# A change to a kernel

A Trainium2 kernel in Tile. Each change is traced through the code before it is run; then its result is given, and at the end why.

## The inputs

From the reference program:

~~~python
kernel_name = 'mk_prb_d4_jaxref_r8_74c107'
~~~

The reference program's inputs, by name, type and shape:

~~~text
L0_attn_x: float32 [16, 256, 128]
L0_attn_W_qkv: float32 [384, 128]
L0_attn_b_qkv: float32 [384]
L0_ffn_Wr: float32 [128, 8]
L0_ffn_W1: float32 [8, 128, 512]
L0_ffn_W2: float32 [8, 512, 128]
L1_attn_log_lambda_raw: float32 [128]
L1_attn_Wb: float32 [128, 128]
L1_attn_bb: float32 [128]
L1_attn_Wc: float32 [128, 128]
L1_attn_bc: float32 [128]
L1_attn_gamma: float32 [128]
L1_attn_beta: float32 [128]
L1_ffn_router_W: float32 [128, 15]
L1_ffn_router_b: float32 [15]
L1_ffn_sW1: float32 [128, 128]
L1_ffn_sb1: float32 [128]
L1_ffn_sW2: float32 [128, 128]
L1_ffn_sb2: float32 [128]
L1_ffn_eW1: float32 [15, 128, 128]
L1_ffn_eb1: float32 [15, 128]
L1_ffn_eW2: float32 [15, 128, 128]
L1_ffn_eb2: float32 [15, 128]
L2_attn_Wq: float32 [128, 128]
L2_attn_Wk: float32 [128, 128]
L2_attn_Wv: float32 [128, 128]
L2_ffn_Wr: float32 [128, 8]
L2_ffn_br: float32 [8]
L2_ffn_W1: float32 [8, 128, 512]
L2_ffn_b1: float32 [8, 512]
L2_ffn_W2: float32 [8, 512, 128]
L2_ffn_b2: float32 [8, 128]
L3_attn_W_attn: float32 [128, 384]
L3_attn_b_attn: float32 [384]
L3_attn_W_proj: float32 [128, 128]
L3_attn_b_proj: float32 [128]
L3_ffn_w_gate: int32 [384, 128]
L3_ffn_w_up: int32 [384, 128]
L3_ffn_w_down: int32 [128, 384]
~~~

## The kernel

This version passes the check below.

~~~python
import math
from contextlib import ExitStack
import numpy as np
import concourse.bass as bass
import concourse.bacc as bacc
import concourse.tile as tile
from concourse import mybir
from concourse.bass_utils import run_bass_kernel_spmd
from concourse.masks import make_identity
from concourse._compat import with_exitstack
F32 = mybir.dt.float32
I32 = mybir.dt.int32
AF = mybir.ActivationFunctionType
ALU = mybir.AluOpType
AX = mybir.AxisListType
PSUM = bass.MemoryType.PSUM
P = 128
T = 256
H = 16
D = 8
BT = 4
BLK = BT * P
E0, FF = 8, 512
E1 = 15
HID = 384
EPS = 1e-5
NEG = -1e30
ROWS = ("b_v0", "b_c", "gamma", "beta", "b_v3", "b_proj", "b_router", "b_r2")
def row_a(m):
    return 8 * ((m + 1) % 4)
def tables(nb):
    f = np.float32
    p = np.arange(P)
    strip, inner = p // 32, p % 32
    own = np.stack([(inner // 8) == m for m in range(4)], 1).astype(f)
    first = np.stack([inner == row_a(m) for m in range(4)], 1).astype(f)
    second = np.stack([inner == row_a(m) + 1 for m in range(4)], 1).astype(f)
    scale = f(1.0 / math.sqrt(D))
    t = {}
    freqs = (f(1.0) / f(10000.0) ** (np.arange(0, D, 2, dtype=f) / f(D))).astype(f)
    ang = np.arange(T, dtype=f)[:, None] * freqs[None, :]
    pair = (p % D) // 2
    t["cos"] = np.cos(ang).astype(f)[:, pair].T
    t["sin"] = np.sin(ang).astype(f)[:, pair].T * np.where(p % 2 == 0, f(-1), f(1))[:, None]
    ang2 = np.arange(nb, dtype=f)[:, None] * freqs[None, :]
    which, sign = (p % D) % (D // 2), np.where(p % D < D // 2, f(1), f(-1))
    turn = (np.cos(ang2).astype(f)[:, which] + np.sin(ang2).astype(f)[:, which] * sign).T
    t["qmask"] = own * scale
    t["kmask"] = own
    t["qmask2"] = (turn[:, :, None] * own[:, None, :] * scale).reshape(P, nb * 4)
    t["kmask2"] = (turn[:, :, None] * own[:, None, :]).reshape(P, nb * 4)
    t["krow"] = first
    t["zero"] = np.zeros((P, 1), f)
    slope = np.stack([0.5 ** (4 * strip + m + 1) for m in range(4)], 1).astype(f)
    t["qrow3"] = second * slope
    pos = np.arange(T, dtype=f)
    t["krow3"] = (first[:, :, None] + second[:, :, None] * pos).reshape(P, 4 * T)
    tri = np.where(p[None, :] <= p[:, None], f(0), f(NEG))
    t["mask3"] = np.concatenate([tri, np.zeros((P, P), f), tri], 1)
    t["upper"] = (p[:, None] < p[None, :]).astype(f)
    t["pick8"] = np.broadcast_to(np.arange(E0, 0, -1, dtype=f), (P, E0))
    t["pick15"] = np.broadcast_to(np.arange(E1, 0, -1, dtype=f), (P, E1))
    at, n = {}, 0
    for k, v in t.items():
        at[k] = (n, n + v.shape[1])
        n += v.shape[1]
    return np.ascontiguousarray(np.concatenate(list(t.values()), 1), dtype=f), at
@with_exitstack
def four_layers(ctx: ExitStack, tc: tile.TileContext, a: dict, out: bass.AP, at: dict):
    nc = tc.nc
    V, S, G, PE = nc.vector, nc.scalar, nc.gpsimd, nc.tensor
    N = a["x"].shape[0]
    NT = N // P
    NBLK = N // BLK
    CAP = max(math.ceil(N * 2 * 1.25 / E0), 1)
    const = ctx.enter_context(tc.tile_pool(name="const", bufs=1))
    wts = ctx.enter_context(tc.tile_pool(name="wts", bufs=1))
    work = ctx.enter_context(tc.tile_pool(name="work", bufs=2))
    small = ctx.enter_context(tc.tile_pool(name="small", bufs=3))
    ps = ctx.enter_context(tc.tile_pool(name="ps", bufs=1, space=PSUM))
    def bank(tag, bufs, name):
        return ps.tile([P, BLK], F32, tag=tag, bufs=bufs, name=name)
    def mm_bank(name):
        return bank("mm", 2, name)
    def po_bank(name):
        return bank("po", 1, name)
    def tr_bank(name):
        return bank("tr", 1, name)
    xb = [const.tile([P, BT, P], F32, tag=f"x{i}", name=f"x{i}") for i in range(NBLK)]
    def load_x(i):
        nc.sync.dma_start(
            xb[i], a["x"][i * BLK : (i + 1) * BLK, :].rearrange("(t p) d -> p t d", p=P)
        )
    def load(name, shape=None, src=None, dtype=F32, tag=None):
        src = a[name] if src is None else src
        t = wts.tile(list(shape or src.shape), dtype, tag=tag or name, name=name)
        nc.sync.dma_start(t, src)
        return t
    for i in range(NBLK):
        load_x(i)
    tab = load("tables")
    def c(name):
        return tab[:, at[name][0] : at[name][1]]
    cols = load("cols")
    rows_w = a["rows"].shape[1]
    rows = load("rows", (P, rows_w), a["rows"].partition_broadcast(P))
    row = {}
    n = 0
    for name in ROWS:
        w = {"b_router": E1, "b_r2": E0}.get(name, P)
        row[name] = rows[:, n : n + w]
        n += w
    def load_moe(l):
        w1 = load(f"W1_{l}", (P, E0, FF), a[f"W1_{l}"].rearrange("e d f -> d e f"), tag="moe1")
        w2 = load(
            f"W2_{l}", (P, E0, FF // P, P), a[f"W2_{l}"].rearrange("e (c p) d -> p e c d", p=P), tag="moe2"
        )
        return w1, w2
    wr0 = load("Wr_0")
    wa0 = load("attn_0")
    moe = {0: load_moe(0)}
    wbc = load("bc_1")
    wr1 = load("router_1")
    sw = load("shared_1")
    ew1 = load("eW1", (P, E1, P), a["eW1"].rearrange("e d h -> d e h"))
    ew2 = load("eW2", (P, E1, P), a["eW2"].rearrange("e h d -> h e d"))
    eb1 = load("eb1")
    eb2 = load("eb2")
    wa2 = load("attn_2")
    wr2 = load("Wr_2")
    b1_2 = load("b1_2")
    b2_2 = load("b2_2")
    wa3 = load("attn_3")
    wproj = load("proj_3")
    ident = const.tile([P, P], F32, tag="ident", name="ident")
    make_identity(nc, ident)
    ones = const.tile([P, P], F32, tag="ones", name="ones")
    V.memset(ones, 1.0)
    eps = const.tile([P, 1], F32, tag="eps", name="eps")
    V.memset(eps, EPS)
    vaug = []
    for i in range(2):
        t = const.tile([P, BT, H, 32], F32, tag=f"vaug{i}", name=f"vaug{i}")
        G.memset(t, 0.0)
        G.memset(t[:, :, :, D : D + 1], 1.0)
        vaug.append(t)
    maxs = const.tile([P, 2, 4, P], F32, tag="maxs", name="maxs")
    G.memset(maxs, 0.0)
    def normalize(srcs, dst_of, name):
        n = len(srcs) * BT
        mv = small.tile([P, n, 2], F32, tag="mv", name=f"mv_{name}")
        for i, src in enumerate(srcs):
            st = small.tile([P, BT, 6], F32, tag="bnst", name=f"bnst_{name}_{i}")
            for t in range(BT):
                V.bn_stats(st[:, t, :], src[:, t, :])
                V.bn_aggr(mv[:, i * BT + t, :], st[:, t, :])
        sd = small.tile([P, n], F32, tag="sd", name=f"sd_{name}")
        S.activation(sd, mv[:, :, 1], AF.Sqrt, bias=eps)
        rs = small.tile([P, n], F32, tag="rstd", name=f"rstd_{name}")
        V.reciprocal(rs, sd)
        for i, src in enumerate(srcs):
            dst = dst_of(i)
            for t in range(BT):
                k = i * BT + t
                V.tensor_scalar(
                    dst[:, t, :], src[:, t, :], mv[:, k, 0:1], rs[:, k : k + 1], ALU.subtract, ALU.mult
                )
    xn, xT = {}, {}
    def pre_norm(l, blks):
        for i in blks:
            xn[i] = work.tile([P, BT, P], F32, tag="xn", bufs=4, name=f"xn{l}_{i}")
        normalize([xb[i] for i in blks], lambda k: xn[blks[k]], f"{l}_{blks[0]}")
        for i in blks:
            tr = tr_bank(f"trx{l}_{i}")
            for t in range(BT):
                PE.transpose(tr[:, t * P : (t + 1) * P], xn[i][:, t, :], ident)
            xT[i] = work.tile([P, BLK], F32, tag="xT", bufs=8, name=f"xT{l}_{i}")
            S.copy(xT[i], tr)
    def route(l, n, ne, k, logits, bias, pick, gates):
        nm = f"{l}_{n}_{nc.next_id()}"
        def wide(tag):
            return small.tile([P, n, ne], F32, tag=tag, bufs=2 if tag == "cur" else 1, name=f"{tag}_{nm}")
        def thin(tag):
            return small.tile([P, n], F32, tag=tag, bufs=2, name=f"{tag}_{nm}")
        def over(x):
            return x.unsqueeze(2).to_broadcast([P, n, ne])
        def along(x):
            return x.unsqueeze(1).to_broadcast([P, n, ne])
        lg = wide("lg")
        if bias is None:
            V.tensor_copy(lg, logits)
        else:
            V.tensor_tensor(lg, logits, along(bias), ALU.add)
        mx = thin("mx")
        V.tensor_reduce(mx, lg, AX.X, ALU.max)
        V.tensor_tensor(lg, lg, over(mx), ALU.subtract)
        S.activation(lg, lg, AF.Exp)
        sm = thin("sm")
        V.tensor_reduce(sm, lg, AX.X, ALU.add)
        rs = thin("rs")
        V.reciprocal(rs, sm)
        pr = wide("pr")
        V.tensor_tensor(pr, lg, over(rs), ALU.mult)
        cur, sel = pr, None
        for i in range(k):
            mx = thin("mx")
            V.tensor_reduce(mx, cur, AX.X, ALU.max)
            key = wide("lg")
            V.tensor_tensor(key, cur, over(mx), ALU.is_equal)
            V.tensor_tensor(key, key, along(pick), ALU.mult)
            mk = thin("mk")
            V.tensor_reduce(mk, key, AX.X, ALU.max)
            hot = wide("hot")
            V.tensor_tensor(hot, key, over(mk), ALU.is_equal)
            if i < k - 1:
                nxt = wide("cur")
                V.scalar_tensor_tensor(nxt, hot, -2.0, cur, ALU.mult, ALU.add)
                cur = nxt
            if sel is None:
                sel = wide("sel")
                V.tensor_copy(sel, hot)
            else:
                V.tensor_tensor(sel, sel, hot, ALU.add)
        V.tensor_tensor(gates, pr, sel, ALU.mult)
    def capacity(g):
        def wide(name):
            return work.tile([P, E0, NT], F32, tag="hT", bufs=6, name=name)
        def over(x):
            return x.unsqueeze(2).to_broadcast([P, E0, NT])
        def total(x, name):
            part = small.tile([P, E0], F32, tag="cap_part", name=f"part_{name}")
            V.tensor_reduce(part, x, AX.X, ALU.add)
            tot = po_bank(f"tot_{name}")
            PE.matmul(tot[:, :E0], ones, part, start=True, stop=True)
            return tot[:, :E0]
        thr = const.tile([P, E0], I32, tag="cap_thr", name="cap_thr")
        V.memset(thr, 0)
        cmp = wide("cap_cmp")
        for bit in range(29, -1, -1):
            cand = small.tile([P, E0], I32, tag="cap_cand", name=f"cand{bit}")
            V.tensor_scalar(cand, thr, 1 << bit, None, ALU.bitwise_or)
            V.tensor_tensor(cmp, g, over(cand.bitcast(F32)), ALU.is_ge)
            tot = total(cmp, f"b{bit}")
            hit = small.tile([P, E0], I32, tag="cap_hit", name=f"hit{bit}")
            V.tensor_scalar(hit, tot, float(CAP), None, ALU.is_ge)
            V.scalar_tensor_tensor(thr, hit, bit, thr, ALU.logical_shift_left, ALU.bitwise_or)
        tf = over(thr.bitcast(F32))
        above = wide("cap_above")
        V.tensor_tensor(above, g, tf, ALU.is_gt)
        V.tensor_tensor(cmp, g, tf, ALU.is_equal)
        room = const.tile([P, E0], F32, tag="cap_room", name="cap_room")
        V.tensor_scalar(room, total(above, "above"), -1.0, float(CAP), ALU.mult, ALU.add)
        flat = cmp.rearrange("p e t -> p (e t)")
        sums = po_bank("cap_sums")
        PE.matmul(sums[:, : E0 * NT], ones, flat, start=True, stop=True)
        keep = wide("cap_keep")
        V.memset(keep, 1.0)
        V.memset(keep[:, :, 0:1], 0.0)
        run = wide("cap_run")
        runf = run.rearrange("p e t -> p (e t)")
        V.tensor_tensor_scan(
            runf, keep.rearrange("p e t -> p (e t)"), sums[:, : E0 * NT], 0.0, ALU.mult, ALU.add
        )
        V.tensor_tensor(runf, runf, sums[:, : E0 * NT], ALU.subtract)
        own = po_bank("cap_own")
        PE.matmul(own[:, : E0 * NT], c("upper"), flat, start=True, stop=True)
        V.tensor_tensor(runf, runf, own[:, : E0 * NT], ALU.add)
        V.tensor_tensor(run, run, over(room), ALU.is_lt)
        V.tensor_tensor(run, run, cmp, ALU.mult)
        V.tensor_tensor(run, run, above, ALU.add)
        V.tensor_tensor(g, g, run, ALU.mult)
    def project(w, i, name):
        pq = mm_bank(name)
        PE.matmul(pq, w, xT[i], start=True, stop=True)
        return pq
    def qk_block(l, i):
        got = []
        for s in range(2):
            f = work.tile([P, BLK], F32, tag=f"qk{s}", name=f"qk{s}_{l}_{i}")
            if l == 0:
                u = work.tile([P, BLK], F32, tag="rope", bufs=1, name=f"rope{s}_{i}")
                for k, (dst, ang) in enumerate(((f, "cos"), (u, "sin"))):
                    pq = project(wa0[:, (2 * s + k) * P : (2 * s + k + 1) * P], i, f"pqk{s}{k}_{i}")
                    V.scalar_tensor_tensor(
                        dst.rearrange("p (b t) -> p b t", t=T),
                        pq.rearrange("p (b t) -> p b t", t=T),
                        cols[:, 2 * s + k : 2 * s + k + 1],
                        c(ang).unsqueeze(1).to_broadcast([P, BLK // T, T]),
                        ALU.add,
                        ALU.mult,
                    )
                G.tensor_tensor(f, f, u, ALU.add)
            else:
                w = wa2 if l == 2 else wa3
                pq = project(w[:, s * P : (s + 1) * P], i, f"pqk{s}_{l}_{i}")
                if l == 2:
                    S.copy(f, pq)
                else:
                    S.activation(f, pq, AF.Identity, bias=cols[:, 4 + s : 5 + s])
            got.append(f)
        return got
    def values(l, i):
        w = {0: wa0[:, 4 * P : 5 * P], 2: wa2[:, 2 * P : 3 * P], 3: wa3[:, 2 * P : 3 * P]}[l]
        pv = mm_bank(f"pv{l}_{i}")
        for t in range(BT):
            PE.matmul(pv[:, t * P : (t + 1) * P], xT[i][:, t * P : (t + 1) * P], w, start=True, stop=True)
        va = vaug[i % 2]
        src = pv.rearrange("p (t h d) -> p t h d", t=BT, h=H)
        dst = va[:, :, :, 0:D]
        if l == 2:
            V.tensor_copy(dst, src)
        else:
            b = row[f"b_v{l}"].rearrange("p (h d) -> p h d", d=D)
            V.tensor_tensor(dst, src, b.unsqueeze(1).to_broadcast([P, BT, H, D]), ALU.add)
        return va
    def attention(l, i):
        qf, kf = qk_block(l, i)
        va = values(l, i)
        causal = l == 3
        if causal:
            G.tensor_tensor(
                xb[i], xb[i], row["b_proj"].unsqueeze(1).to_broadcast([P, BT, P]), ALU.add
            )
        for bb in range(BLK // T):
            b = i * (BLK // T) + bb
            nm = f"{l}_{b}"
            tk = slice(bb * T, (bb + 1) * T)
            q0 = work.tile([P, 4, T], F32, tag="q0", name=f"q0_{nm}")
            ka = work.tile([P, 4, T], F32, tag="ka", name=f"ka_{nm}")
            qm = c("qmask2")[:, b * 4 : b * 4 + 4] if l == 2 else c("qmask")
            km = c("kmask2")[:, b * 4 : b * 4 + 4] if l == 2 else c("kmask")
            for m in range(4):
                qrow = c("qrow3")[:, m : m + 1] if causal else c("zero")
                G.tensor_scalar(q0[:, m, :], qf[:, tk], qm[:, m : m + 1], qrow, ALU.mult, ALU.add)
                if causal:
                    V.scalar_tensor_tensor(
                        ka[:, m, :], kf[:, tk], km[:, m : m + 1],
                        c("krow3")[:, m * T : (m + 1) * T], ALU.mult, ALU.add,
                    )
                else:
                    G.tensor_scalar(
                        ka[:, m, :], kf[:, tk], km[:, m : m + 1], c("krow")[:, m : m + 1], ALU.mult, ALU.add
                    )
            mx = maxs
            qa = work.tile([P, 4, T], F32, tag="qa", bufs=1, name=f"qa_{nm}")
            for m in range(4):
                for j in range(4):
                    st = slice(32 * j, 32 * j + 32)
                    at_col = 32 * j + row_a(m)
                    s1 = bank("s", 3, f"s1_{nm}_{m}{j}")
                    if not causal:
                        for q in range(2):
                            PE.matmul(
                                s1[:, q * T : (q + 1) * T], q0[st, m, q * P : (q + 1) * P], ka[st, m, :],
                                start=True, stop=True,
                            )
                        V.tensor_reduce(
                            mx[:, :, m, at_col], s1.rearrange("p (q k) -> p q k", q=2), AX.X, ALU.max
                        )
                    else:
                        PE.matmul(s1[:, 0:P], q0[st, m, 0:P], ka[st, m, 0:P], start=True, stop=True)
                        PE.matmul(s1[:, P : P + T], q0[st, m, P:T], ka[st, m, :], start=True, stop=True)
                        for q, (lo, hi) in enumerate(((0, P), (P, P + T))):
                            junk = work.tile([P, T], F32, tag="junk", name=f"junk_{nm}_{m}{j}{q}")
                            V.tensor_tensor_reduce(
                                junk[:, : hi - lo], s1[:, lo:hi], c("mask3")[:, lo:hi], 1.0, -3e38,
                                ALU.add, ALU.max, mx[:, q, m, at_col : at_col + 1],
                            )
                if m % 2:
                    tr = tr_bank(f"trm_{nm}_{m}")
                    for k in range(2):
                        for q in range(2):
                            PE.transpose(
                                tr[:, k * T + q * P : k * T + (q + 1) * P], mx[:, q, m - 1 + k, :], ident
                            )
                    V.tensor_tensor(
                        qa[:, m - 1 : m + 1, :].rearrange("p m t -> p (m t)"),
                        q0[:, m - 1 : m + 1, :].rearrange("p m t -> p (m t)"),
                        tr, ALU.subtract,
                    )
            y = work.tile([P, 2, P], F32, tag="y", name=f"y_{nm}")
            for m in range(4):
                pr = []
                for j in range(4):
                    st = slice(32 * j, 32 * j + 32)
                    s2 = bank("s", 3, f"s2_{nm}_{m}{j}")
                    w = P + T if causal else 2 * T
                    PE.matmul(s2[:, 0:T], ka[st, m, 0:P], qa[st, m, :], start=True, stop=True)
                    PE.matmul(
                        s2[:, T:w], ka[st, m, P:T], qa[st, m, 2 * T - w :], start=True, stop=True
                    )
                    e = work.tile([P, 2 * T], F32, tag="e", bufs=5, name=f"e_{nm}_{m}{j}")
                    S.activation(e[:, :w], s2[:, :w], AF.Exp)
                    if causal:
                        dg = e.rearrange("p (g k) -> p g k", g=2)[:, :, 0:P]
                        G.affine_select(
                            dg, dg, pattern=[[0, 2], [1, P]], compare_op=ALU.is_ge, fill=0.0,
                            base=0, channel_multiplier=-1,
                        )
                    pr.append(e)
                av = bank("av", 1, f"av_{nm}_{m}")
                for k in range(2):
                    for j in range(4):
                        w0 = P if causal and k else 0
                        PE.matmul(
                            av[32 * j : 32 * j + 32, w0:T],
                            va[:, 2 * bb + k, 4 * j + m, :],
                            pr[j][:, k * T : k * T + T - w0],
                            start=k == 0, stop=k == 1,
                        )
                avs = work.tile([P, T], F32, tag="avs", name=f"avs_{nm}_{m}")
                V.tensor_copy(avs, av[:, :T])
                tr = tr_bank(f"tra_{nm}_{m}")
                for q in range(2):
                    PE.transpose(tr[:, q * P : (q + 1) * P], avs[:, q * P : (q + 1) * P], ident)
                t4 = tr[:, :T].rearrange("p (q j d) -> p q j d", q=2, d=32)
                rc = small.tile([P, 2, 4, 1], F32, tag="rc", name=f"rc_{nm}_{m}")
                V.reciprocal(rc, t4[:, :, :, D : D + 1])
                V.tensor_tensor(
                    y.rearrange("p q (j f) -> p q j f", f=32)[:, :, :, 8 * m : 8 * m + 8],
                    t4[:, :, :, 0:D], rc.to_broadcast([P, 2, 4, D]), ALU.mult,
                )
            xs = xb[i][:, 2 * bb : 2 * bb + 2, :]
            if not causal:
                G.tensor_tensor(xs, xs, y, ALU.add)
            else:
                tr = tr_bank(f"try_{nm}")
                for q in range(2):
                    PE.transpose(tr[:, q * P : (q + 1) * P], y[:, q, :], ident)
                yT = work.tile([P, T], F32, tag="yT", name=f"yT_{nm}")
                S.copy(yT, tr[:, :T])
                po = po_bank(f"poy_{nm}")
                for q in range(2):
                    PE.matmul(po[:, q * P : (q + 1) * P], yT[:, q * P : (q + 1) * P], wproj, start=True, stop=True)
                V.tensor_tensor(xs, xs, po[:, :T].rearrange("p (q d) -> p q d", q=2), ALU.add)
    def logits_of(i, w, ne, po, at_tile):
        for t in range(BT):
            k = at_tile + t
            PE.matmul(po[:, k * ne : (k + 1) * ne], xT[i][:, t * P : (t + 1) * P], w, start=True, stop=True)
    def add_gated(i, po, gate):
        for t in range(BT):
            V.scalar_tensor_tensor(
                xb[i][:, t, :], po[:, t * P : (t + 1) * P], gate(t), xb[i][:, t, :], ALU.mult, ALU.add
            )
    def experts(l, i, w1, w2, bias, gate):
        nf = FF // P
        for e in range(E0):
            hs = []
            for f in range(nf):
                hT = work.tile([P, BLK], F32, tag="hT", bufs=6, name=f"hT{l}_{i}_{e}{f}")
                hs.append(hT)
                ph = mm_bank(f"ph{l}_{i}_{e}{f}")
                PE.matmul(ph, w1[:, e, f * P : (f + 1) * P], xT[i], start=True, stop=True)
                if bias is None:
                    S.activation(hT, ph, AF.Relu)
                else:
                    S.activation(hT, ph, AF.Relu, bias=bias[:, e * nf + f : e * nf + f + 1])
            po = po_bank(f"po{l}_{i}_{e}")
            for t in range(BT):
                for f in range(nf):
                    PE.matmul(
                        po[:, t * P : (t + 1) * P], hs[f][:, t * P : (t + 1) * P], w2[:, e, f, :],
                        start=f == 0, stop=f == nf - 1,
                    )
            add_gated(i, po, lambda t: gate(e, t))
    def gates_T(l, i, g, ne):
        tr = tr_bank(f"trg{l}_{i}")
        for t in range(BT):
            PE.transpose(tr[:ne, t * P : (t + 1) * P], g[:, t, :], ident)
        gT = work.tile([ne, BLK], F32, tag="gT", bufs=1, name=f"gT{l}_{i}")
        V.tensor_copy(gT, tr[:ne, :])
        return gT
    def add_rows(i, po):
        xf = xb[i].rearrange("p t d -> p (t d)")
        V.tensor_tensor(xf, xf, po, ALU.add)
    g0 = const.tile([P, E0, NT], F32, tag="g0", name="g0")
    lg0 = bank("av", 1, "lg0")
    for i in range(0, NBLK, 2):
        blks = list(range(i, min(i + 2, NBLK)))
        pre_norm(0, blks)
        for k in blks:
            logits_of(k, wr0, E0, lg0, k * BT)
    route(
        0, NT, E0, 2, lg0[:, : NT * E0].rearrange("p (t e) -> p t e", e=E0), None, c("pick8"),
        g0.rearrange("p e t -> p t e"),
    )
    capacity(g0)
    for i in range(NBLK):
        attention(0, i)
        experts(0, i, *moe[0], None, lambda e, t, i=i: g0[:, e, i * BT + t : i * BT + t + 1])
    lam = const.tile([P, 3], F32, tag="lam", name="lam")
    S.activation(lam[:, 0:1], cols[:, 6:7], AF.Exp, scale=-1.0)
    V.tensor_scalar(lam[:, 0:1], lam[:, 0:1], 1.0, None, ALU.add)
    V.reciprocal(lam[:, 0:1], lam[:, 0:1])
    V.tensor_scalar(lam[:, 1:2], lam[:, 0:1], -1.0, 1.0, ALU.mult, ALU.add)
    V.tensor_tensor(lam[:, 2:3], lam[:, 1:2], cols[:, 7:8], ALU.mult)
    decay = const.tile([P, BLK], F32, tag="decay", name="decay")
    V.memset(decay, 1.0)
    V.tensor_scalar(decay, decay, lam[:, 0:1], None, ALU.mult)
    V.memset(decay.rearrange("p (b t) -> p b t", t=T)[:, :, 0:1], 0.0)
    def recurrence(blks):
        zs = {}
        for i in blks:
            pb = mm_bank(f"pb_{i}")
            PE.matmul(pb, wbc[:, 0:P], xT[i], start=True, stop=True)
            v = work.tile([P, BLK], F32, tag="qk0", name=f"v1_{i}")
            S.activation(v, pb, AF.Identity, bias=lam[:, 2:3], scale=lam[:, 1:2])
            h = work.tile([P, BLK], F32, tag="qk1", name=f"h1_{i}")
            V.tensor_tensor_scan(h, decay, v, 0.0, ALU.mult, ALU.add)
            po = po_bank(f"po1_{i}")
            for t in range(BT):
                PE.matmul(
                    po[:, t * P : (t + 1) * P], h[:, t * P : (t + 1) * P], wbc[:, P : 2 * P],
                    start=True, stop=True,
                )
            z = zs[i] = work.tile([P, BT, P], F32, tag="z", bufs=2, name=f"z_{i}")
            V.tensor_tensor(z, xn[i], po.rearrange("p (t d) -> p t d", t=BT), ALU.add)
            G.tensor_tensor(z, z, row["b_c"].unsqueeze(1).to_broadcast([P, BT, P]), ALU.add)
        normalize([zs[i] for i in blks], lambda k: zs[blks[k]], f"z_{blks[0]}")
        for i in blks:
            z = zs[i]
            G.tensor_tensor(z, z, row["gamma"].unsqueeze(1).to_broadcast([P, BT, P]), ALU.mult)
            G.tensor_tensor(z, z, row["beta"].unsqueeze(1).to_broadcast([P, BT, P]), ALU.add)
            G.tensor_tensor(xb[i], xb[i], z, ALU.add)
    def experts_1(i):
        lg = po_bank(f"lg1_{i}")
        logits_of(i, wr1, E1, lg, 0)
        cw = small.tile([P, BT, E1 + 1], F32, tag="cw", name=f"cw_{i}")
        V.memset(cw[:, :, E1 : E1 + 1], 1.0)
        route(
            1, BT, E1, 3, lg[:, : BT * E1].rearrange("p (t e) -> p t e", e=E1), row["b_router"],
            c("pick15"), cw[:, :, 0:E1],
        )
        cT = gates_T(1, i, cw, E1 + 1)
        for e in range(-1, E1):
            w1 = sw[:, 0:P] if e < 0 else ew1[:, e, :]
            w2 = sw[:, P : 2 * P] if e < 0 else ew2[:, e, :]
            b1 = cols[:, 8:9] if e < 0 else eb1[:, e : e + 1]
            ph = mm_bank(f"ph1_{i}_{e}")
            PE.matmul(ph, w1, xT[i], start=True, stop=True)
            hT = work.tile([P, BLK], F32, tag="hT", bufs=6, name=f"h1T_{i}_{e}")
            S.activation(hT, ph, AF.Relu, bias=b1)
            po = po_bank(f"po1_{i}_{e}")
            for t in range(BT):
                s = slice(t * P, (t + 1) * P)
                PE.matmul(po[:, s], hT[:, s], w2, start=True, stop=e >= 0)
                if e < 0:
                    PE.matmul(po[:, s], cT[:, s], eb2, start=False, stop=True)
            if e < 0:
                add_rows(i, po)
            else:
                add_gated(i, po, lambda t: cw[:, t, e : e + 1])
    for i in range(0, NBLK, 2):
        blks = list(range(i, min(i + 2, NBLK)))
        pre_norm(1, blks)
        recurrence(blks)
        for k in blks:
            experts_1(k)
    moe[2] = load_moe(2)
    for i in range(0, NBLK, 2):
        blks = list(range(i, min(i + 2, NBLK)))
        pre_norm(2, blks)
        for k in blks:
            attention(2, k)
            lg = po_bank(f"lg2_{k}")
            logits_of(k, wr2, E0, lg, 0)
            g = small.tile([P, BT, E0], F32, tag="g2", name=f"g2_{k}")
            route(
                2, BT, E0, 1, lg[:, : BT * E0].rearrange("p (t e) -> p t e", e=E0), row["b_r2"],
                c("pick8"), g,
            )
            gT = gates_T(2, k, g, E0)
            po = po_bank(f"pb2_{k}")
            for t in range(BT):
                s = slice(t * P, (t + 1) * P)
                PE.matmul(po[:, s], gT[:, s], b2_2, start=True, stop=True)
            add_rows(k, po)
            experts(2, k, *moe[2], b1_2, lambda e, t, g=g: g[:, t, e : e + 1])
    w3i = load("ffn_3", dtype=I32, tag="eW1")
    w3 = wts.tile([P, 3, HID], F32, tag="eW2", name="w3")
    V.tensor_scalar(w3, w3i.rearrange("p (s h) -> p s h", s=3), float(np.float32(1.0 / 127.0)), None, ALU.mult)
    nh = HID // P
    def gated(i):
        hs = []
        for f in range(nh):
            s = slice(f * P, (f + 1) * P)
            pg = project(w3[:, 0, s], i, f"pg_{i}_{f}")
            g = work.tile([P, BLK], F32, tag="hT", bufs=6, name=f"g3_{i}_{f}")
            S.activation(g, pg, AF.Silu)
            pu = project(w3[:, 1, s], i, f"pu_{i}_{f}")
            h = work.tile([P, BLK], F32, tag="hT", bufs=6, name=f"h3_{i}_{f}")
            V.tensor_tensor(h, pu, g, ALU.mult)
            hs.append(h)
        po = po_bank(f"po3_{i}")
        for t in range(BT):
            s = slice(t * P, (t + 1) * P)
            for f in range(nh):
                PE.matmul(po[:, s], hs[f][:, s], w3[:, 2, f * P : (f + 1) * P], start=f == 0, stop=f == nh - 1)
        add_rows(i, po)
    for i in range(0, NBLK, 2):
        blks = list(range(i, min(i + 2, NBLK)))
        pre_norm(3, blks)
        for k in blks:
            attention(3, k)
            gated(k)
            nc.sync.dma_start(
                out[k * BLK : (k + 1) * BLK, :].rearrange("(t p) d -> p t d", p=P), xb[k]
            )
def layout(i):
    cat, asc = np.concatenate, np.ascontiguousarray
    nb = i["L0_attn_x"].shape[0]
    swap = np.arange(P) ^ 1
    w, b = i["L0_attn_W_qkv"], i["L0_attn_b_qkv"]
    q, k, v = w[:P], w[P : 2 * P], w[2 * P :]
    bq, bk, bv = b[:P], b[P : 2 * P], b[2 * P :]
    b3 = i["L3_attn_b_attn"]
    a = {
        "x": i["L0_attn_x"].reshape(nb * T, P),
        "tables": tables(nb)[0],
        "cols": np.stack(
            [bq, bq[swap], bk, bk[swap], b3[:P], b3[P : 2 * P], i["L1_attn_log_lambda_raw"],
             i["L1_attn_bb"], i["L1_ffn_sb1"]], 1,
        ),
        "rows": cat(
            [bv, i["L1_attn_bc"], i["L1_attn_gamma"], i["L1_attn_beta"], b3[2 * P :], i["L3_attn_b_proj"],
             i["L1_ffn_router_b"], i["L2_ffn_br"]]
        )[None, :],
        "Wr_0": i["L0_ffn_Wr"],
        "attn_0": cat([q, q[swap], k, k[swap], v], 0).T,
        "W1_0": i["L0_ffn_W1"],
        "W2_0": i["L0_ffn_W2"],
        "bc_1": cat([i["L1_attn_Wb"], i["L1_attn_Wc"]], 0).T,
        "router_1": i["L1_ffn_router_W"],
        "shared_1": cat([i["L1_ffn_sW1"], i["L1_ffn_sW2"]], 1),
        "eW1": i["L1_ffn_eW1"],
        "eW2": i["L1_ffn_eW2"],
        "eb1": i["L1_ffn_eb1"].T,
        "eb2": cat([i["L1_ffn_eb2"], i["L1_ffn_sb2"][None, :]], 0),
        "attn_2": cat([i["L2_attn_Wq"], i["L2_attn_Wk"], i["L2_attn_Wv"]], 0).T,
        "Wr_2": i["L2_ffn_Wr"],
        "W1_2": i["L2_ffn_W1"],
        "b1_2": i["L2_ffn_b1"].reshape(E0 * FF // P, P).T,
        "W2_2": i["L2_ffn_W2"],
        "b2_2": i["L2_ffn_b2"],
        "attn_3": i["L3_attn_W_attn"],
        "proj_3": i["L3_attn_W_proj"],
        "ffn_3": cat(
            [i["L3_ffn_w_gate"].T, i["L3_ffn_w_up"].T,
             i["L3_ffn_w_down"].T.reshape(HID // P, P, P).transpose(1, 0, 2).reshape(P, HID)], 1,
        ),
    }
    return {n: asc(x) for n, x in a.items()}
def kernel(**inputs):
    inputs = {n: np.asarray(x) for n, x in inputs.items()}
    shape = inputs["L0_attn_x"].shape
    nc = bacc.Bacc("TRN2", target_bir_lowering=False, num_devices=1)
    arrays, args = {}, {}
    for name, x in layout(inputs).items():
        arrays[f"in_{name}"] = x
        args[name] = nc.dram_tensor(f"in_{name}", x.shape, mybir.dt.from_np(x.dtype), kind="ExternalInput").ap()
    out = nc.dram_tensor("out_0", (shape[0] * T, P), F32, kind="ExternalOutput").ap()
    with tile.TileContext(nc) as tc:
        four_layers(tc, args, out, tables(shape[0])[1])
    r = run_bass_kernel_spmd(nc, [arrays], core_ids=[0])
    return r.results[0]["out_0"].reshape(shape)
~~~

## The check

Each version is built for the chip and then run in the instruction-level simulator with its race detector on. The run must end, and the outputs must be finite and agree with the reference within bounds. A version can fail by a data race, a semaphore race, a deadlock, NaN or inf, wrong values, a read of memory that it has not written, or a refusal by the build. The simulator fills memory that was never written with NaN and refuses most reads of bytes that still belong to an earlier tile. Tile gives a tile its slot at its first write; tiles of one tag take their slots in the order in which the code first writes them, while other ready work may be reordered; a deadlock over slots is found when the kernel is built.

## Change 1, to the kernel above

~~~diff
--- before.py
+++ after.py
@@ -57,6 +57,7 @@
     t["krow3"] = (first[:, :, None] + second[:, :, None] * pos).reshape(P, 4 * T)
     tri = np.where(p[None, :] <= p[:, None], f(0), f(NEG))
     t["mask3"] = np.concatenate([tri, np.zeros((P, P), f), tri], 1)
+    t["mask3t"] = tri.T
     t["upper"] = (p[:, None] < p[None, :]).astype(f)
     t["pick8"] = np.broadcast_to(np.arange(E0, 0, -1, dtype=f), (P, E0))
     t["pick15"] = np.broadcast_to(np.arange(E1, 0, -1, dtype=f), (P, E1))
@@ -344,28 +345,29 @@
             mx = maxs
             qa = work.tile([P, 4, T], F32, tag="qa", bufs=1, name=f"qa_{nm}")
             for m in range(4):
+                s1 = [bank("s", 4, f"s1_{nm}_{m}{j}") for j in range(4)]
+                for q in range(2):
+                    for j in range(4):
+                        st = slice(32 * j, 32 * j + 32)
+                        lo = q * P if causal else q * T
+                        w = P if causal and q == 0 else T
+                        PE.matmul(
+                            s1[j][:, lo : lo + w], q0[st, m, q * P : (q + 1) * P], ka[st, m, 0:w],
+                            start=True, stop=True,
+                        )
                 for j in range(4):
-                    st = slice(32 * j, 32 * j + 32)
                     at_col = 32 * j + row_a(m)
-                    s1 = bank("s", 3, f"s1_{nm}_{m}{j}")
                     if not causal:
-                        for q in range(2):
-                            PE.matmul(
-                                s1[:, q * T : (q + 1) * T], q0[st, m, q * P : (q + 1) * P], ka[st, m, :],
-                                start=True, stop=True,
-                            )
                         V.tensor_reduce(
-                            mx[:, :, m, at_col], s1.rearrange("p (q k) -> p q k", q=2), AX.X, ALU.max
+                            mx[:, :, m, at_col], s1[j].rearrange("p (q k) -> p q k", q=2), AX.X, ALU.max
                         )
-                    else:
-                        PE.matmul(s1[:, 0:P], q0[st, m, 0:P], ka[st, m, 0:P], start=True, stop=True)
-                        PE.matmul(s1[:, P : P + T], q0[st, m, P:T], ka[st, m, :], start=True, stop=True)
-                        for q, (lo, hi) in enumerate(((0, P), (P, P + T))):
-                            junk = work.tile([P, T], F32, tag="junk", name=f"junk_{nm}_{m}{j}{q}")
-                            V.tensor_tensor_reduce(
-                                junk[:, : hi - lo], s1[:, lo:hi], c("mask3")[:, lo:hi], 1.0, -3e38,
-                                ALU.add, ALU.max, mx[:, q, m, at_col : at_col + 1],
-                            )
+                        continue
+                    for q, (lo, hi) in enumerate(((0, P), (P, P + T))):
+                        junk = work.tile([P, T], F32, tag="junk", bufs=1, name=f"junk_{nm}_{m}{j}{q}")
+                        V.tensor_tensor_reduce(
+                            junk[:, : hi - lo], s1[j][:, lo:hi], c("mask3")[:, lo:hi], 1.0, -3e38,
+                            ALU.add, ALU.max, mx[:, q, m, at_col : at_col + 1],
+                        )
                 if m % 2:
                     tr = tr_bank(f"trm_{nm}_{m}")
                     for k in range(2):
@@ -381,24 +383,25 @@
             y = work.tile([P, 2, P], F32, tag="y", name=f"y_{nm}")
             for m in range(4):
                 pr = []
+                s2 = [bank("s", 4, f"s2_{nm}_{m}{j}") for j in range(4)]
+                w = P + T if causal else 2 * T
+                for k in range(2):
+                    for j in range(4):
+                        st = slice(32 * j, 32 * j + 32)
+                        PE.matmul(
+                            s2[j][:, k * T : w if k else T], ka[st, m, k * P : (k + 1) * P],
+                            qa[st, m, 2 * T - w if k else 0 :], start=True, stop=True,
+                        )
                 for j in range(4):
-                    st = slice(32 * j, 32 * j + 32)
-                    s2 = bank("s", 3, f"s2_{nm}_{m}{j}")
-                    w = P + T if causal else 2 * T
-                    PE.matmul(s2[:, 0:T], ka[st, m, 0:P], qa[st, m, :], start=True, stop=True)
-                    PE.matmul(
-                        s2[:, T:w], ka[st, m, P:T], qa[st, m, 2 * T - w :], start=True, stop=True
-                    )
+                    if causal:
+                        dg = s2[j].rearrange("p (g k) -> p g k", g=2)[:, :, 0:P]
+                        V.tensor_tensor(
+                            dg, dg, c("mask3t").unsqueeze(1).to_broadcast([P, 2, P]), ALU.add
+                        )
                     e = work.tile([P, 2 * T], F32, tag="e", bufs=5, name=f"e_{nm}_{m}{j}")
-                    S.activation(e[:, :w], s2[:, :w], AF.Exp)
-                    if causal:
-                        dg = e.rearrange("p (g k) -> p g k", g=2)[:, :, 0:P]
-                        G.affine_select(
-                            dg, dg, pattern=[[0, 2], [1, P]], compare_op=ALU.is_ge, fill=0.0,
-                            base=0, channel_multiplier=-1,
-                        )
+                    S.activation(e[:, :w], s2[j][:, :w], AF.Exp)
                     pr.append(e)
-                av = bank("av", 1, f"av_{nm}_{m}")
+                av = tr_bank(f"av_{nm}_{m}")
                 for k in range(2):
                     for j in range(4):
                         w0 = P if causal and k else 0
@@ -474,7 +477,7 @@
         xf = xb[i].rearrange("p t d -> p (t d)")
         V.tensor_tensor(xf, xf, po, ALU.add)
     g0 = const.tile([P, E0, NT], F32, tag="g0", name="g0")
-    lg0 = bank("av", 1, "lg0")
+    lg0 = po_bank("lg0")
     for i in range(0, NBLK, 2):
         blks = list(range(i, min(i + 2, NBLK)))
         pre_norm(0, blks)
~~~

### Trace

1. The diff in order.
 - `t["mask3t"] = tri.T` adds 128 columns to the tables input, between `mask3` and `upper`.
 - Score pass: tag `s` goes from 3 to 4 banks, and four `s1` tiles are made per m. Matmuls run q outer and j inner, and the reductions follow. `junk` goes from 2 buffers to 1.
 - Probability pass: four `s2` tiles are made per m, with matmuls k outer and j inner. The causal `G.affine_select` on `e` becomes a `V.tensor_tensor` add of `mask3t` onto `s2[j]` in PSUM, before the Exp.
 - `av` moves from tag `av` to tag `tr`.
 - `lg0` moves from tag `av` to tag `po`.

2. PSUM space. Every tile is [128, 512] fp32, which is one 2 KiB bank. Before: mm 2 + po 1 + tr 1 + s 3 + av 1 = 8. After: mm 2 + po 1 + tr 1 + s 4 = 8. No `bank("av", ...)` call remains, since both its uses are replaced, and both `s` call sites give 4. The banks fit exactly.

3. SBUF space. The table tile grows by 128 × 4 = 512 B per partition. `junk` loses one [P, 256] fp32 buffer, 1024 B. The net is 512 B less than the passing version, so space cannot run out here.

4. Table offsets. `at[k]` is filled by iterating `t.items()` and the array is concatenated from `t.values()`, so `upper`, `pick8` and `pick15` shift consistently. `kernel` and `layout` both call `tables` with the same batch count. `c("mask3t")` is loaded with the rest of `tab` before any use. `tri.T` has shape (128, 128), as `concatenate(..., 1)` needs.

5. Score matmul indices. Non-causal q=0: lo=0, w=256, `s1[j][:, 0:256]` from `ka[st, m, 0:256]`. For q=1: lo=256, columns 256:512. The reduce reads all 512, all written. Causal q=0: lo=0, w=128, columns 0:128. For q=1: lo=128, w=256, columns 128:384. The readers use (0,128) and (128,384), the old extents exactly. The output width equals the moving width in each case.

6. Could the second `start=True` in a bank destroy the first half? The Trainium skill's PSUM page says `first_mm` clears bits over the bank and not data. The two halves are disjoint columns and neither is accumulated again, so both survive.

7. Adjacent matmuls now use different row tiles: st = 0:32, 32:64, 64:96, 96:128. The PSUM page forbids two row tiles writing one bank × quadrant at once. Does any bank get two? In one m, `s1[0]`..`s1[3]` are live together, so they occupy four distinct banks, and bank j is written only by row tile j for both q. The next group reuses a bank only after that tile's release, which follows the Vector reduction or the Exp; that reader itself waited on the matmuls. The same holds for `s2`. The collision suspicion fails on the four separate tiles.

8. Slots of `s` by hand. At m=0, first writes are j=0,1,2,3 under q=0, taking 4 slots; q=1 writes need no new slot. At m=1, `s1[0]` waits for the m=0 j=0 reduction, whose two matmuls were already issued. Likewise through m=3. Then `s2[0]` of m=0 waits for the m=3 j=0 reduction. With 3 buffers the fourth write would have stuck ahead of every reader; with 4 it does not. `junk` is never read, so its one slot is released by its own writer, and the next Vector write can follow.

9. Probability matmuls. For k=0: `s2[j][:, 0:T]`, keys `0:P`, `qa[st, m, 0:]`, width 256. For k=1 non-causal: w=512, columns 256:512, `qa[..., 0:]`, width 256. For k=1 causal: w=384, columns 256:384, keys 128:256, `qa[..., 128:]`, width 128. The conditional expressions inside the slices parse as `(w if k else T)` and `(2*T-w if k else 0)`. The Exp reads `:w`, fully written in both cases.

10. The new mask. `dg` covers columns 0:128 and 256:384, both written by step 9; the unwritten 384:512 is untouched. Partitions are keys and columns are queries. `tri[q, k]` is 0 for k ≤ q, so `tri.T[k, q]` is 0 for k ≤ q and -1e30 otherwise. The removed select kept `query - key >= 0`: the same set, diagonal included. Columns 128:256 pair keys 0:127 with queries 128:255, all allowed, and stay unmasked.

11. Is the operand legal? VectorE reads one PSUM tensor (`dg`) and one SBUF tensor (the mask with a zero step), and writes fp32 to PSUM. The PSUM page allows one PSUM input and requires 4-byte writes. In-place use has identical input and output patterns, so each element is read before its own write. Values: finite minus 1e30 stays finite, and Exp far negative goes to 0. A masked score that was large before is now suppressed ahead of the Exp, so overflow becomes less likely.

12. Ordering around the mask. The removed GpSimd op sat between Exp and the `av` matmuls; now `e` passes directly from ScalarE to TensorE. The chain is PE write, V read/write, S read on one tile `s2[j]`, each a tracked tile access on the same bytes, and Tile emits the waits. V on bank j while PE writes bank j+1 is a different bank.

13. `av` in the single `tr` slot. Predecessor at m=0 is `trm_..3`, consumed by the subtract into `qa`, which all `s2` depend on. Then `av` is written, `avs` copies it, and `tra` takes the slot after that copy. `tra` is read by the reciprocal and the multiply into `y`, then `av` of m=1. At m=3 `tra` is followed by `try` or the next `trm`. No tile needs its successor first, so no cycle. In code order `e` needs 4 of 5 slots before `av` frees them; an early `e` of m+1 takes the fifth and later ones wait on `av`, which needs none of them.

14. Accumulation in `av`. For each quadrant, k=0 starts over 0:T and k=1 adds over w0:T. The bank is private to `av` until release, so no transpose can clear bits between k=0 and k=1. All contract over 128 partitions, a single row tile; the four outputs are separate column tiles.

15. `lg0` in `po`. The first loop calls `pre_norm` (tag `tr`) and `logits_of`, with no other `po` tile. `route` reads logits once through `V.tensor_copy(lg, logits)`. The next `po` tile is `tot_b29` in `capacity`, which depends on the gates after that copy. The slot frees in time.

16. Weighing. No fault was met. The riskiest new access is the in-place causal add on `s2[j]`; it closes through `[:, :, 0:P]` on written columns and `tri.T` matching the old select. Second is the four-bank group, closed by `bank("s", 4, ...)` and the total of 8. The forecast is that the version builds and agrees with the reference.

Verdict before the run: it passes the check (chance of passing: 92 in 100).

### Result

The version passed the check.

## Why change 1 passed

A near version deadlocked:

~~~text
DeadlockException: Deadlock detected!
Tile cw_3_8136 (needed by I-8137, InstMemset from kernel.py::532) is waiting for a slot of tag 'cw' of pool 'small' (bufs=3); all of that tag's slots are held by cw_0_7208, cw_1_7480, cw_2_7864.
Tile trx0_2_233 (needed by I-234, InstMatmult from kernel.py::176) is waiting for a slot of tag 'tr' of pool 'ps' (bufs=1); all of that tag's slots are held by lg0_144.
Tile xn0_6_310 (needed by I-335, InstTensorScalarPtr from kernel.py::165) is waiting for a slot of tag 'xn' of pool 'work' (bufs=4); all of that tag's slots are held by xn0_2_200, xn0_3_201, xn0_4_255, xn0_5_256.
[cut]
~~~

From that version to this one:

~~~diff
--- before.py
+++ after.py
@@ -58,4 +58,5 @@
     tri = np.where(p[None, :] <= p[:, None], f(0), f(NEG))
     t["mask3"] = np.concatenate([tri, np.zeros((P, P), f), tri], 1)
+    t["mask3t"] = tri.T
     t["upper"] = (p[:, None] < p[None, :]).astype(f)
     t["pick8"] = np.broadcast_to(np.arange(E0, 0, -1, dtype=f), (P, E0))
@@ -363,5 +364,5 @@
                         continue
                     for q, (lo, hi) in enumerate(((0, P), (P, P + T))):
-                        junk = work.tile([P, T], F32, tag="junk", name=f"junk_{nm}_{m}{j}{q}")
+                        junk = work.tile([P, T], F32, tag="junk", bufs=1, name=f"junk_{nm}_{m}{j}{q}")
                         V.tensor_tensor_reduce(
                             junk[:, : hi - lo], s1[j][:, lo:hi], c("mask3")[:, lo:hi], 1.0, -3e38,
@@ -393,12 +394,11 @@
                         )
                 for j in range(4):
+                    if causal:
+                        dg = s2[j].rearrange("p (g k) -> p g k", g=2)[:, :, 0:P]
+                        V.tensor_tensor(
+                            dg, dg, c("mask3t").unsqueeze(1).to_broadcast([P, 2, P]), ALU.add
+                        )
                     e = work.tile([P, 2 * T], F32, tag="e", bufs=5, name=f"e_{nm}_{m}{j}")
                     S.activation(e[:, :w], s2[j][:, :w], AF.Exp)
-                    if causal:
-                        dg = e.rearrange("p (g k) -> p g k", g=2)[:, :, 0:P]
-                        G.affine_select(
-                            dg, dg, pattern=[[0, 2], [1, P]], compare_op=ALU.is_ge, fill=0.0,
-                            base=0, channel_multiplier=-1,
-                        )
                     pr.append(e)
                 av = tr_bank(f"av_{nm}_{m}")
@@ -478,5 +478,5 @@
         V.tensor_tensor(xf, xf, po, ALU.add)
     g0 = const.tile([P, E0, NT], F32, tag="g0", name="g0")
-    lg0 = tr_bank("lg0")
+    lg0 = po_bank("lg0")
     for i in range(0, NBLK, 2):
         blks = list(range(i, min(i + 2, NBLK)))
~~~

The easiest place to break was the bank for `lg0`. It stays live across the whole first loop: each trip writes more columns through `logits_of(k, wr0, E0, lg0, k * BT)`, and its only reader is `route`, after the loop. Each trip also needs transposes: `pre_norm` writes a `tr_bank` tile, and `xT` is copied from it.

The near version had `lg0 = tr_bank("lg0")`, and `tr` has one buffer. The message says `trx0_2_233` waits for `tr`, held by `lg0_144`. `lg0` took the slot after blocks 0 and 1 had been transposed. It cannot be released until block 2's logits are written; those need `xT[2]`, which needs `trx0_2`. That is a cycle. The `xn0_6` wait follows, since `xn0_2` to `xn0_5` are untransposed. The `cw_3` line is likely a consequence too: its memset has no inputs and can be reached early.

`lg0 = po_bank("lg0")` cuts the cycle. No other `po` tile is written in that loop, and the next, `tot_b29`, depends on gates made after `V.tensor_copy(lg, logits)`. The former kernel was protected by the separate `av` bank. The rule comes from the task's slot rules, the code and the message. `av` itself can share `tr`, because `avs` copies it out before `tra` is written.

On a chip. No chip run of this version is shown, and a pass in the simulator leaves that open.

The trace in hindsight. The forecast was right. Step 15 decided it: no other `po` tile in the first loop, and one early reader. Step 16 ranks the causal add as riskiest and omits `lg0`, though the near run failed there. Step 13 is false in "At m=3 `tra` is followed by `try` or the next `trm`": after a block's last non-causal attention the next `tr` tile can also be `trg2` (layer 2) or, after layer 0, `trx1_0`; these create no cycle. Step 13 is also false in that all `s2` depend on the subtract that consumes `trm_..3`: that subtract writes `qa[:, 2:4, :]`, while `s2` of m=0 and m=1 read `qa[:, 0:2, :]`, written by the subtract at m=1. This makes no cycle either, since the m=3 subtract needs only `q0` and its own transposes, and no `av`. In step 8, "With 3 buffers the fourth write would have stuck ahead of every reader" is a guess, not run: ready q=1 matmuls may be reordered ahead. The pass settles the slot doubts of steps 8, 13 and 15 for the build, and the mask values in the simulator.

To carry over. When an accumulator-like PSUM tile is moved to another single-buffer tag, list every tile of that tag first written between its first write and last read, and check whether any of its remaining writes or reads depends on one of them.
